# A change to a kernel

A Trainium2 kernel in raw Bass. Each change is traced through the code before it is run; then its result is given, and at the end why.

## The inputs

From the reference program:

~~~python
kernel_name = 'mk_conv_seq_d4_conv_nchw64_578b1a'
~~~

The reference program's inputs, by name, type and shape:

~~~text
x: float32 [4, 64, 64, 64]
L0_conv_dwh_w: float32 [64, 1, 3, 1]
L0_conv_dwh_b: float32 [64]
L0_conv_dww_w: float32 [64, 1, 1, 3]
L0_conv_dww_b: float32 [64]
L0_conv_conv_w: float32 [64, 64, 1, 1]
L0_conv_conv_b: float32 [64]
L0_conv_bn_g: float32 [64]
L0_conv_bn_b: float32 [64]
L0_conv_bn_m: float32 [64]
L0_conv_bn_v: float32 [64]
L0_conv_ln_g: float32 [64]
L0_conv_ln_b: float32 [64]
L0_conv_in_proj_w: float32 [256, 64]
L0_conv_convd_w: float32 [128, 1, 4]
L0_conv_convd_b: float32 [128]
L0_conv_x_proj_w: float32 [36, 128]
L0_conv_dt_proj_w: float32 [128, 4]
L0_conv_dt_proj_b: float32 [128]
L0_conv_A_log: float32 [128, 16]
L0_conv_Dp: float32 [128]
L0_conv_out_proj_w: float32 [64, 128]
L1_conv_hd_w: float32 [96, 64]
L1_conv_hm_in_w: float32 [384, 96]
L1_conv_hm_conv_w: float32 [192, 1, 4]
L1_conv_hm_conv_b: float32 [192]
L1_conv_hm_xproj_w: float32 [198, 192]
L1_conv_hm_dproj_w: float32 [192, 6]
L1_conv_hm_dproj_b: float32 [192]
L1_conv_hm_A_log: float32 [192, 96]
L1_conv_hm_D: float32 [192]
L1_conv_hm_out_w: float32 [96, 192]
L1_conv_hu_w: float32 [64, 96]
L1_conv_hn_gamma: float32 [64]
L1_conv_hn_beta: float32 [64]
L1_conv_hn_mean: float32 [64]
L1_conv_hn_var: float32 [64]
L1_conv_wd_w: float32 [96, 64]
L1_conv_wm_in_w: float32 [384, 96]
L1_conv_wm_conv_w: float32 [192, 1, 4]
L1_conv_wm_conv_b: float32 [192]
L1_conv_wm_xproj_w: float32 [198, 192]
L1_conv_wm_dproj_w: float32 [192, 6]
L1_conv_wm_dproj_b: float32 [192]
L1_conv_wm_A_log: float32 [192, 96]
L1_conv_wm_D: float32 [192]
L1_conv_wm_out_w: float32 [96, 192]
L1_conv_wu_w: float32 [64, 96]
L1_conv_wn_gamma: float32 [64]
L1_conv_wn_beta: float32 [64]
L1_conv_wn_mean: float32 [64]
L1_conv_wn_var: float32 [64]
L2_conv_w1: float32 [32, 64, 3, 3]
L2_conv_b1: float32 [32]
L2_conv_w2: float32 [9, 32, 1, 1]
L2_conv_b2: float32 [9]
L3_conv_in_proj_w: float32 [256, 64]
L3_conv_conv_w: float32 [128, 4]
L3_conv_conv_b: float32 [128]
L3_conv_x_proj_w: float32 [36, 128]
L3_conv_dt_proj_w: float32 [128, 4]
L3_conv_dt_proj_b: float32 [128]
L3_conv_A_log: float32 [128, 16]
L3_conv_D: float32 [128]
L3_conv_out_proj_w: float32 [64, 128]
L3_conv_proj_w: float32 [64, 64]
L3_conv_proj_b: float32 [64]
L3_conv_ln_g: float32 [64]
L3_conv_ln_b: float32 [64]
~~~

## The kernel

This version passes the check below. Parts that the changes do not touch are left out, as marked.

~~~python
from contextlib import ExitStack
import numpy as np
import concourse.bass as bass
from concourse import mybir
F32 = mybir.dt.float32
BF16 = mybir.dt.bfloat16
ALU = mybir.AluOpType
ACT = mybir.ActivationFunctionType
AX_X = mybir.AxisListType.X
B, C, H, W = 4, 64, 64, 64
L = H * W
NT = B * L
TOK = 512
ROWS = TOK // W
# ... lines 15 to 17 left out
HIST = 3
SLOT = HIST + TOK
PADR = 2 * H + 3
PADW = W + 2
# ... lines 22 to 24 left out
DX = 192
NX = 96
RX = 6
EX = 96
JB = DX // 64
SEQ = 64
NSEQ = TOK // SEQ
TB = 2 * SEQ
JQ = DX // 16
# ... lines 34 to 40 left out
        def sb(name, shape):
            return ctx.enter_context(nc.sbuf_tensor("a_" + name, shape, F32))
# ... lines 43 to 53 left out
        ident = sb("ident", [128, 128])
        scale = sb("scale", [128, 1])
# ... lines 56 to 70 left out
        s_img = [sem(f"a_image_loaded{n}") for n in range(4)]
# ... lines 72 to 79 left out
        CHUNKS = [(0, 0, 2 * ROWS + 1), (0, 2 * ROWS + 1, 5 * ROWS + 1), (0, 5 * ROWS + 1, H), (1, 0, H)]
# ... lines 81 to 228 left out
def phase_mamba(nc, sem, ident_in, tag, w, u_s, res_s, out_s, reset, final):
    with ExitStack() as ctx:
        def sb(name, shape, dtype=F32):
            return ctx.enter_context(nc.sbuf_tensor(tag + name, shape, dtype))
# ... lines 233 to 236 left out
        ident = sb("ident", [128, 128])
# ... lines 238 to 269 left out
        sp = sb("softplus", [D, TOK])
# ... lines 271 to 285 left out
        pf = ps("pf", [128, TOK])
# ... lines 287 to 289 left out
        py = ps("py", [128, 2, TOK])
# ... lines 291 to 306 left out
        s_res = [sem(tag + "residual0"), sem(tag + "residual1")]
        s_ready, s_done, s_out = sem(tag + "ready"), sem(tag + "tile_done"), sem(tag + "stored")
# ... lines 309 to 312 left out
        s_bb, s_cb, s_a, s_c = (sem(tag + n) for n in ("b_bcast", "c_bcast", "decay", "c_copied"))
        s_b, s_h, s_g, s_y = (sem(tag + n) for n in ("dbx", "states", "c_times_h", "y_added"))
        s_clear, s_sel = sem(tag + "sel_cleared"), sem(tag + "sel_made")
        s_st, s_yz, s_o = (sem(tag + n) for n in ("state_kept", "gated", "out_proj"))
# ... lines 317 to 325 left out
        with nc.Block() as block:
# ... lines 327 to 574 left out
            def _(pool):
                tt = nc.gpsimd.tensor_tensor
# ... lines 577 to 611 left out
            def _(pe):
# ... lines 613 to 644 left out
                def add(i, p, n):
# ... lines 646 to 696 left out
                for n in range(NS - LAG, NS):
                    add(TILES - 1, 1, n)
# ... lines 699 to 705 stand in the diff
        def ps(name, shape):
            return ctx.enter_context(nc.psum_tensor(tag + name, shape, F32))
        ident = sb("ident", [128, 128])
        tri = sb("tri", [128, TB])
        mask = sb("mask", [128, JB * TB])
# ... lines 711 to 742 left out
        pieces = sb("pieces", [128, 3, JB * TB], BF16)
        bct = sb("bct", [128, 2, 2 * 2 * NX])
        lt = sb("lt", [128, 2, 2 * JQ, TB], BF16)
        cbuf = sb("cbuf", [128, 2, 16, DX])
        rbuf = sb("rbuf", [128, 2, 16, DX])
# ... lines 748 to 757 stand in the diff
        pf = ps("pf", [128, 512])
        s_w, s_prep, s_wps, s_aexp, s_ac = (sem(tag + n) for n in ("weights", "prep_step", "weight_product", "a_exp", "a_step"))
        s_go, s_xt, s_pd = sem(tag + "prepared"), sem(tag + "input"), sem(tag + "pieces_stored")
        s_pad, s_clip, s_asel, s_dec = (sem(tag + n) for n in ("input_cleared", "a_clipped", "a_pieces", "decay_made"))
        s_lt = [sem(tag + "pieces_loaded0"), sem(tag + "pieces_loaded1")]
        s_ff, s_fe = sem(tag + "front_full"), sem(tag + "front_free")
        s_th, s_tz, s_act, s_ln, s_dt, s_sf, s_sfx = (sem(tag + n) for n in ("sig_x", "sig_z", "act_step", "log", "dt",
                                                                            "prefix", "suffix"))
        s_p1, s_rest, s_p2, s_pc = (sem(tag + n) for n in ("piece1", "piece_rest", "piece2", "piece3"))
        s_dx, s_dxt, s_e, s_c, s_r = (sem(tag + n) for n in ("dx", "dx_turned", "exponents", "c_made", "ratio_made"))
        s_x, s_z, s_wd, s_add, s_tr = (sem(tag + n) for n in ("products", "sums", "weighted", "added", "tree"))
# ... lines 769 to 775 stand in the diff
        TURNS = (NT2 - 2) // BODY
        TERM_S = (0, 0, 0, 1, 1, 1, 2, 2)
        TERM_A = (0, 1, 2, 0, 1, 2, 0, 1)
        Y_AT, O_AT, X_AT, DT_AT, BC_AT, Z_AT = 2, 3, 4, 5, 6, 7
        Y_SLOTS = {8: (0, 1), 9: (2, 3), 10: (4,), 11: (5,)}
# ... lines 781 to 791 stand in the diff
            return i >> bits if isinstance(i, int) else (i >> bits).with_bounds(min_val=0, max_val=1)
        def bodies(eng):
            yield 0, 0, 0, True, False
            with eng.Fori(0, TURNS) as m:
                for k in range(1, BODY + 1):
# ... lines 797 to 803 stand in the diff
        inT = raw[0:EX, 128:128 + 2 * DX]
        outw2 = raw[0:EX, 512:512 + 2 * DX].rearrange("e (j g d) -> e j g d", j=JB, g=2)
        upT = raw[0:EX, 1024:1024 + C]
        xpr2 = raw[0:RX, 1280:1280 + 2 * DX].rearrange("r (j g d) -> r j g d", j=JB, g=2)
        dtT = raw[0:RX, 1792:1792 + DX]
# ... lines 809 to 819 left out
        with nc.Block() as block:
            @block.sync
            def _(sp):
                def ld(dst, src):
                    sp.dma_start(dst, src).then_inc(s_w, 16)
                ld(ident[:], ident_in)
                for i in range(8):
                    ld(am[16 * i:16 * i + 16].rearrange("p (m n) -> p m n", n=NX),
                       w["alog"].rearrange("(m d) n -> d m n", d=16))
                for g in range(2):
                    q = slice(64 * g, 64 * g + 64)
                    ld(cols[q], w["cols"].rearrange("(j d) n -> d j n", j=JB))
# ... lines 832 to 838 stand in the diff
                        q = slice(64 * g, 64 * g + 64)
                        src = x_s[:, g * HT * TOK:(g + 1) * HT * TOK].rearrange("c (b h w) -> c b h w", b=2, w=W)
                        if vertical:
                            src = src[:, bass.ds(b2, 1), :, bass.ds(row, NSEQ)].squeeze(1)
                            dst = xt3[q, HIST:HIST + SEQ, half * NSEQ:(half + 1) * NSEQ]
                        else:
                            src = src[:, bass.ds(b2, 1), bass.ds(row, NSEQ), :].squeeze(1)
                            dst = xt3[q, half * NSEQ:(half + 1) * NSEQ, HIST:HIST + SEQ]
                        sp.dma_start(dst, src).then_inc(s_xt, 16)
# ... lines 848 to 870 stand in the diff
                v = nc.vector
                k = [0]
                def step(ins):
                    k[0] += 1
# ... lines 875 to 886 stand in the diff
                step(v.memset(consts[:], 1e-5))
# ... lines 888 to 916 left out
                for j in range(JB):
                    for g in range(2):
                        q = slice(64 * g, 64 * g + 64)
                        v.tensor_copy(wo[q, j, q], pz[q, 0, j * 64:j * 64 + 64])
                dve.wait_ge(s_aexp, 1)
# ... lines 922 to 928 stand in the diff
                    step(v.tensor_scalar(am, am, 5.0, None, ALU.min))
# ... lines 930 to 936 left out
                    v.scalar_tensor_tensor(asel, around, pick[:, 2:3], asel, ALU.mult, ALU.add).then_inc(s_asel, 1)
# ... lines 938 to 941 left out
                def make_xc(F, q):
                    dve.wait_ge(s_th, F + 1)
                    v.tensor_tensor(xc[:, q].rearrange("p j t -> p (j t)"), pf[:, 0:JB * TB], th[:],
                                    ALU.mult).then_inc(s_fe, 1)
                def prefix(F):
                    dve.wait_ge(s_dt, F + 1)
                    v.tensor_tensor_scan(sf[:], mask[:], dt[:], 0.0, ALU.mult, ALU.add).then_inc(s_sf, 1)
                def make_gate(F, q):
                    dve.wait_ge(s_tz, F + 1)
                    v.tensor_tensor(gate[:, q], pf[:, 0:JB * TB], th[:], ALU.mult).then_inc(s_fe, 1)
# ... lines 952 to 955 left out
                def product(T, par, P, bc_done):
# ... lines 957 to 960 left out
                    if P == 0:
                        dve.wait_ge(s_dxt, T + 1)
                        dve.wait_ge(s_fe, bc_done)
                    if P % 8 == 0:
                        dve.wait_ge(s_c, T * GRP + 3 * ch + 3)
# ... lines 966 to 971 left out
                    for m in range(2):
                        ins = v.scalar_tensor_tensor(
                            xr[:, P % 3, m * DX:(m + 1) * DX], cbuf[:, ch % 2, (n + m) % 16, :],
                            bct[:, par, g * 2 * NX + n + m:g * 2 * NX + n + m + 1], pdx[:, g * DX:(g + 1) * DX],
                            ALU.mult, ALU.mult)
                    ins.then_inc(s_x, 1)
                def dx_copy(F):
# ... lines 979 to 999 stand in the diff
                a_pieces()
# ... lines 1001 to 1035 left out
            def _(act):
# ... lines 1037 to 1066 left out
                def sig_z(f):
                    act.wait_ge(s_ff, f + 1)
                    a.activation(th[:], pf[:, 0:JB * TB], ACT.Sigmoid).then_inc(s_tz, 1)
                def parts(f):
                    act.wait_ge(s_ff, f + 1)
                    a.activation(ab[:], pf[:, 0:JB * TB], ACT.Abs).then_inc(s_act, 1)
                    a.activation(rl[:], pf[:, 0:JB * TB], ACT.Relu).then_inc(s_fe, 1)
# ... lines 1074 to 1078 left out
                def bc_copy(f, q):
                    act.wait_ge(s_ff, f + 1)
                    a.activation(bct[:, q], pf[:, 0:4 * NX], ACT.Copy).then_inc(s_fe, 1)
                def piece1(F):
                    act.wait_ge(s_sfx, F + 1)
                    if not (isinstance(F, int) and F == 0):
                        act.wait_ge(s_pd, F * 96)
                    a.activation(pieces[:, 0], sfx[:], ACT.Copy).then_inc(s_p1, 1)
                def piece2(F):
                    act.wait_ge(s_rest, F + 1)
                    a.activation(pieces[:, 1], rest[:], ACT.Copy).then_inc(s_p2, 1)
# ... lines 1090 to 1097 stand in the diff
                        a.activation(to[:], pf[:, 0:TB], ACT.Identity, bias=bsc[:, 1:2],
                                     scale=bsc[:, 0:1]).then_inc(s_fe, 1)
                def c_group(T, ch, j, free):
                    G = 3 * ch + j
                    if free:
                        act.wait_ge(s_z, T * PAIRS + 8 * ch - 8)
                    act.wait_ge(s_e, T * GRP + 2 * GRP + G + 1)
# ... lines 1105 to 1123 stand in the diff
                        act.wait_ge(s_fe, bc_done)
                    for P in mine[part:] if part == len(CUTS) - 1 else mine[part:part + 1]:
                        g, n, i = P // 48, (P % 48) * 2, SCALED.index(P)
                        if not start or i >= RING:
                            act.wait_ge(s_z, T * PAIRS + (SCALED[i - RING] + 1 if i >= RING else
                                                          SCALED[i - RING] + 1 - PAIRS))
                        for m in range(2):
                            ins = a.activation(tb[:, i % RING, m, :], tri[:], ACT.Copy,
                                               scale=bct[:, q, g * 2 * NX + n + m:g * 2 * NX + n + m + 1])
                        ins.then_inc(s_tb, 1)
                def r_group(T, ch, j, free):
                    G = 3 * ch + j
                    if free:
                        act.wait_ge(s_wd, T * PAIRS + 8 * ch - 6)
                    a.activation(rbuf[:, ch % 2, :, 64 * j:64 * j + 64].rearrange("p n (b d) -> p b n d", b=2),
                                 pe_e[:, G % 2 * 2:G % 2 * 2 + 2, :].rearrange("p b (n d) -> p b n d", d=32),
                                 ACT.Sigmoid, bias=R_BIAS, scale=-1.0).then_inc(s_r, 1)
# ... lines 1141 to 1150 left out
                for d in range(13, 16):
                    last = a.activation(decay[:, :, :, d], asel.rearrange("p (m n) -> p m n", n=NX), ACT.Identity,
                                        scale=low4[:, d:d + 1])
                last.then_inc(s_dec, 1)
                for j in range(2):
# ... lines 1156 to 1166 stand in the diff
                    for ch in range(12):
                        if ch == 11:
                            if last:
                                break
                            TT, nx, free, slot, ready = F, 0, True, q, base + BC_AT + 1
                        else:
                            TT, nx, free, slot, ready = T, ch + 1, not (first and ch == 0), par, None
                        fresh = first and ch == 0
# ... lines 1175 to 1182 left out
                        if not last:
# ... lines 1184 to 1186 left out
                                bc_copy(base + BC_AT, q)
                            if ch == 7:
# ... lines 1189 to 1195 stand in the diff
                            if ch == 3:
                                sig_x(base + X_AT)
# ... lines 1198 to 1205 left out
            def _(pool):
                tt = nc.gpsimd.tensor_tensor
                pool.wait_ge(s_go, 1)
                def steps(F):
                    pool.wait_ge(s_ln, F + 1)
                    tt(dt[:], rl[:], ab[:], ALU.subtract).then_inc(s_dt, 1)
# ... lines 1212 to 1222 left out
                def remainder(F):
                    pool.wait_ge(s_p1, F + 1)
                    tt(rest[:], sfx[:], pieces[:, 0], ALU.subtract).then_inc(s_rest, 1)
# ... lines 1226 to 1253 stand in the diff
                        pool.wait_ge(s_ff, T * 6 + Y_AT + 1)
                    tt(yb[:, :, g, :], sm[:, g, 0].rearrange("p (j d) -> p j d", j=JB),
                       sm[:, g, 1].rearrange("p (j d) -> p j d", j=JB), ALU.add).then_inc(s_add, 1)
# ... lines 1257 to 1261 left out
                for d in range(11, 13):
                    last = nc.gpsimd.tensor_scalar(decay[:, :, :, d], asel.rearrange("p (m n) -> p m n", n=NX),
                                                   low4[:, d:d + 1], None, ALU.mult)
                last.then_inc(s_dec, 1)
                for T, par, half, first, last in bodies(pool):
# ... lines 1267 to 1281 stand in the diff
                                make_dx(F, q)
                            if U == 26:
                                suffix(F)
                            if U == 29:
                                remainder(F)
# ... lines 1287 to 1293 stand in the diff
                pe.wait_ge(s_w, 16 * NW)
                t.matmul(pe_e[:, 0, 0:2 * DX], down2, inT, start=True, stop=True).then_inc(s_wps, 1)
                for kk in range(JB):
                    t.matmul(pe_e[:, 1 + kk, 0:DX], xpr2[:, kk].rearrange("r g d -> r (g d)"), dtT, start=True,
# ... lines 1298 to 1301 left out
                pe.wait_ge(s_go, 1)
                def front_bias(f, row):
                    if not (isinstance(f, int) and f == 0):
                        pe.wait_ge(s_fe, f)
# ... lines 1306 to 1335 left out
                def gate_proj(F, f, j):
                    if j == 0:
                        pe.wait_ge(s_fe, f)
# ... lines 1339 to 1346 left out
                def turn_dx(F, used):
                    pe.wait_ge(s_dx, F + 1)
                    if used is not None:
                        pe.wait_ge(s_x, used)
                    for j in range(JB):
                        mm = t.matmul(pdx[:, 0:2 * DX].rearrange("p (g e) -> p g e", g=2)[:, :, 64 * j:64 * j + 64],
                                      dx[:, j, :], ident[:].rearrange("p (g e) -> p g e", g=2), start=True, stop=True)
                    mm.then_inc(s_dxt, 1)
                def turn_y(T, q, f, k):
# ... lines 1356 to 1362 stand in the diff
                    else:
                        mm = t.matmul(dst, yb[:, j].rearrange("p g d -> p (g d)"), ident[:], start=False, stop=True)
                        if k == 2 * JB - 1:
                            mm.then_inc(s_ff, 1)
                def out_proj(f, j):
                    if j == 0:
                        pe.wait_ge(s_fe, f)
# ... lines 1370 to 1372 left out
                def fill(T, par, ch, j, b):
                    G = 3 * ch + j
                    if b == 0:
                        pe.wait_ge(s_r, T * GRP + G + 1)
                    g, n0 = ch // 6, ch % 6 * 16
                    for h in range(2):
                        m = j * 4 + 2 * b + h
                        dst = pe_e[:, G % 2 * 2 + b, :].rearrange("p (n d) -> p n d", d=32)[:, :, 16 * h:16 * h + 16]
                        mm = t.matmul(dst, lt[:, par, g * JQ + m, :], decay[:, m, n0:n0 + 16, :], start=True, stop=True)
                    if b == 1:
                        mm.then_inc(s_e, 1)
# ... lines 1384 to 1419 left out
                for T, par, half, first, last in bodies(pe):
                    F, q = T + 1, 1 - par
                    base = T * 6
                    for P in range(PAIRS):
                        ch, at = P // 8, P % 8
# ... lines 1425 to 1459 left out
                                gate_proj(F, base + Z_AT, P - 51)
                for k in range(2 * JB):
# ... lines 1462 to 1468 stand in the diff
        def ps(name, shape):
# ... lines 1470 to 1475 stand in the diff
        w2T = sb("w2T", [2 * MID, K9])
        w2 = sb("w2", [2 * MID, 2, K9])
# ... lines 1478 to 1486 left out
        sm = sb("sm", [128, BLK * 2])
# ... lines 1488 to 1498 left out
        s_w, s_prep, s_go = sem("f_weights"), sem("f_prep_step"), sem("f_prepared")
        s_h, s_h1, s_h2, s_l, s_lx = sem("f_conv1"), sem("f_biased"), sem("f_leaky"), sem("f_logits"), sem("f_shifted")
        s_d, s_ex, s_nw, s_t = sem("f_softmax_step"), sem("f_exp"), sem("f_weights_negated"), sem("f_transposed")
# ... lines 1502 to 1507 stand in the diff
            if isinstance(i, int):
                return i // TPB * (H + 1) + i % TPB * ROWS
            return (i >> 3).with_bounds(min_val=0, max_val=1) * (H + 1) + (i & 7) * ROWS
# ... lines 1511 to 1517 left out
            yield HT - 1, 1, (HT - 1) // 2, False, False
# ... lines 1519 to 1530 stand in the diff
                        i = m * 2 + p
                        sp.wait_ge(s_sum, i * (K9 - 1) + 2 * (K9 - 1))
                        for g in range(2):
                            q = slice(g * C, (g + 1) * C)
                            t = m * 2 + p + g * HT
                            sp.dma_start(x_s[:, bass.ds(t * TOK, TOK)], ot[q, p, :]).then_inc(s_out[p], 16)
# ... lines 1537 to 1540 left out
                sp.dma_start(slots_s[:, 0, 0:HIST], zero[:]).then_inc(s_edge, 16)
# ... lines 1542 to 1545 left out
            def _(dve):
                v = nc.vector
                k = [0]
                def step(ins):
# ... lines 1550 to 1555 stand in the diff
                v.memset(sel[:], 0.0)
# ... lines 1557 to 1573 left out
                def shifted(T):
                    dve.wait_ge(s_l, T + 1)
                    v.tensor_tensor(lg[:], pl[:, 0:BLK * 2 * K9].rearrange("p (m n) -> p m n", n=K9),
                                    b2r[:].unsqueeze(1).broadcast_to([128, BLK * 2, K9]), ALU.add).then_inc(s_d, 1)
# ... lines 1578 to 1591 left out
                def spread(T):
                    if not (isinstance(T, int) and T == 0):
                        dve.wait_ge(s_t, T)
                    v.tensor_scalar(lg[:, :, CENTER:CENTER + 1], lg[:, :, CENTER:CENTER + 1], 2.0, None,
                                    ALU.add).then_inc(s_nw, 1)
# ... lines 1597 to 1606 left out
                def product(T, n):
                    dve.wait_ge(s_wb, T * K9 + n + 1)
                    dve.wait_ge(s_sum, T * (K9 - 1) + max(n, 1))
                    v.tensor_tensor(pr[:, n, :].rearrange("p (r c) -> p r c", c=W),
                                    pw[:, n % 3, :].rearrange("p (r c) -> p r c", c=W),
                                    acc[:, bass.ds(row(T) + n // 3, ROWS), n % 3:n % 3 + W], ALU.mult).then_inc(s_pr, 1)
# ... lines 1613 to 1615 left out
                spread(0)
# ... lines 1617 to 1622 stand in the diff
                        if more and n == 1:
# ... lines 1624 to 1634 left out
            def _(act):
                a = nc.scalar
                act.wait_ge(s_w, 16 * NW)
                act.wait_ge(s_go, 1)
                def biased(T):
# ... lines 1640 to 1642 left out
                    a.activation(h1[:], ph[0:2 * MID, :], ACT.Identity, bias=b1[:]).then_inc(s_h1, 1)
# ... lines 1644 to 1668 left out
            def _(pool):
                tt = nc.gpsimd.tensor_tensor
# ... lines 1671 to 1680 left out
            def _(pe):
# ... lines 1682 to 1707 left out
                def spread(T, p, n):
                    if n == 0:
                        pe.wait_ge(s_wt, T + 1)
                    if n >= 3 or not (isinstance(T, int) and T == 0):
# ... lines 1712 to 1723 stand in the diff
                        spread(T, p, n)
# ... lines 1725 to 1731 left out
def build(nc, ins, out):
    seq_s = nc.dram_tensor("seq_s", [C, NT], F32).ap()
    hn_s = nc.dram_tensor("hn_s", [C, TILES + 1, SLOT], F32).ap()
    first_s = nc.dram_tensor("first_s", [C, NT], F32).ap()
# ... lines 1736 to 1741 stand in the diff
    def run(phase, *args, **kw):
        with nc.cleanup_on_exit():
# ... lines 1744 to 1753 stand in the diff
    def cc(*xs):
        return np.ascontiguousarray(np.concatenate([x.reshape(x.shape[0], -1) for x in xs], axis=1))
    t = np.ascontiguousarray
    out = {"x": t(a["x"].transpose(1, 0, 2, 3).reshape(C, NT)), "ident": np.eye(128, dtype=np.float32)}
# ... lines 1758 to 1795 left out
def kernel(**inputs):
# ... lines 1797 to 1799 left out
    arrays, ins = {}, {}
    for name, a in layouts(inputs).items():
        arrays[f"in_{name}"] = a
        ins[name] = nc.dram_tensor(f"in_{name}", a.shape, mybir.dt.from_np(a.dtype), kind="ExternalInput").ap()
# ... lines 1804 to 1808 left out
~~~

## The check

Each version is built for the chip and then run in the instruction-level simulator with its race detector on. The run must end, and the outputs must be finite and agree with the reference within bounds. A version can fail by a data race, a semaphore race, a deadlock, NaN or inf, wrong values, a read of memory that it has not written, or a refusal by the build. The simulator fills memory that was never written with NaN and refuses most reads of bytes that still belong to an earlier tile. The race detector takes semaphore waits and drains, with what follows from them, as order. Queue order serves between TensorE's matmuls and transposes, except in the row-tile case below; on another engine it does not order a compute instruction's write after an earlier compute instruction's read, whatever the distance. It also counts as data races, when nothing orders them, two engines on one PSUM bank and 32-partition quadrant, reads included; two matmuls from different row tiles of one tiling mode into one bank and quadrant; and two Pool instructions in which different Q7 cores both read or both write the same 16 partitions, the cores being counted from each operand's start partition. A wait on an engine's compute instruction covers its earlier compute instructions. Most reads of SBUF or PSUM bytes last written under another tensor's name are refused, padding included.

## Change 1, to the kernel above

~~~diff
--- before.py
+++ after.py
@@ -699,7 +699,7 @@
                 out_proj(TILES - 1, 1)
                 if final:
                     variance(TILES - 1, 1)
-def phase_axis(nc, sem, ident_in, tag, w, x_s, pd_s, acc, vertical):
+def phase_axis(nc, sem, ident_in, tag, w, x_s, pd_s, acc_s, vertical):
     with ExitStack() as ctx:
         def sb(name, shape, dtype=F32):
             return ctx.enter_context(nc.sbuf_tensor(tag + name, shape, dtype))
@@ -748,10 +748,16 @@
         xr = sb("xr", [128, 3, 2 * DX])
         wr = sb("wr", [128, 3, 4, DX])
         sm = sb("sm", [128, 2, 4, DX])
-        tb = sb("tb", [128, 4, 2, TB])
+        held = sb("held", [128, 2, 8, DX])
+        sent = sb("sent", [128, 2, 8, DX])
+        tb = sb("tb", [128, 6, 2, TB])
         yb = sb("yb", [128, JB, 2, 64])
         yz = th[:].rearrange("p (j t) -> p j t", j=JB)
-        to = sb("to", [128, TB])
+        if vertical:
+            stage = sb("stage", [128, H, 16])
+        else:
+            to = sb("to", [128, TB])
+            image = sb("image", [128, 2, TB])
         pe_e = ps("pe_e", [128, 4, 512])
         pz = ps("pz", [128, 2, 512])
         pdx = ps("pdx", [128, 512])
@@ -769,7 +775,9 @@
         s_r0, s_res = sem(tag + "residual_step"), sem(tag + "residual")
         s_xs = sem(tag + "columns_copied")
         s_tb = sem(tag + "scaled_triangle")
-        s_cb, s_xo, s_dxs = sem(tag + "c_times_b"), sem(tag + "other_products"), sem(tag + "dx_copied")
+        s_xo, s_dxs = sem(tag + "other_products"), sem(tag + "dx_copied")
+        s_da = sem(tag + "block_accumulated")
+        s_img, s_st = sem(tag + "image_loaded"), sem(tag + "image_stored")
         PAIRS, GRP, UN = 96, 36, 24
         NT2 = NT // (2 * TB)
         BODY = 6
@@ -781,11 +789,23 @@
         X_SLOTS = {20: (0,), 21: (1,), 22: (2,), 23: (3,), 24: (4, 5), 25: (6, 7), 26: (8,), 27: (9,), 28: (10,), 29: (11,)}
         DT_SLOTS = {33: (0, 1), 34: (2,), 35: (3,), 36: (4,), 37: (5,), 38: (6,), 39: (7,), 40: (8,)}
         BC_SLOTS = {44: (0,), 45: (1,), 46: (2,), 47: (3,), 48: (4, 5)}
-        OTHER = [P for P in range(PAIRS) if P % 8 == 7 or P % 16 == 11]
-        WIDE = [P for P in range(PAIRS) if P % 8 in (1, 5) or P % 16 == 3 or P in (26, 74)]
-        SCALED = WIDE
-        NS2, RING = len(SCALED), 4
+        OTHER = [P for P in range(4, PAIRS) if P % 8 in (3, 7) or P % 16 == 13]
+        WIDE = [P for P in range(PAIRS) if P % 2 == 1 and P not in OTHER]
+        SCALED = [P for P in range(PAIRS) if P % 2 == 1]
+        NS2, RING = len(SCALED), 6
         OWN = PAIRS - len(OTHER)
+        SENT = (0, 2, 4, 6, 8)
+        KEPT = [u for u in range(UN) if u // 2 not in SENT]
+        LATE = KEPT[-2]
+        ADD_NO, NA = {}, 0
+        for u in KEPT[1:]:
+            NA += 1
+            ADD_NO[u] = NA
+            if u == LATE:
+                NA += 2
+                HELD_NO = NA
+        NA += 1
+        ND = len(SENT) - 1
         def own(P):
             return sum(1 for k in range(P) if k not in OTHER)
         def upper(i, bits):
@@ -797,7 +817,7 @@
                     yield m * BODY + k, k % 2, m * (BODY // 2) + (k + 1) // 2, False, False
             for T in range(TURNS * BODY + 1, NT2):
                 yield T, T % 2, (T + 1) // 2, False, T == NT2 - 1
-        CUTS = (0, 1)
+        CUTS = (0, 1, 2)
         raw = cbuf[:].rearrange("p a n d -> p (a n d)")
         raw2 = rbuf[:].rearrange("p a n d -> p (a n d)")
         down2 = raw[0:EX, 0:128]
@@ -832,7 +852,9 @@
                     ld(bn[q], w["bn"])
                     ld(brow[:, :, q], w["rows"].rearrange("r (j d) -> j r d", j=JB))
                 def place(tile):
-                    return (0, 0) if isinstance(tile, int) else (sp.snap(upper(tile, 3)), sp.snap((tile & 7) * NSEQ))
+                    if isinstance(tile, int):
+                        return tile >> 3, (tile & 7) * NSEQ
+                    return sp.snap(upper(tile, 3)), sp.snap((tile & 7) * NSEQ)
                 def load_x(at, half):
                     b2, row = at
                     for g in range(2):
@@ -848,23 +870,60 @@
                 sp.wait_ge(s_pad, 1)
                 load_x(place(0), 0)
                 sp.wait_ge(s_go, 1)
-                with sp.Fori(0, NT2 // 8) as m:
+                def val(x):
+                    return x if isinstance(x, int) else sp.snap(x)
+                def store_columns(G):
+                    sp.wait_ge(s_fe, val(G * 24 + 4 * 6 + O_AT + 1))
+                    ring = G % 2 * 8 if isinstance(G, int) else sp.snap((G & 1) * 8)
+                    cols4 = acc_s.rearrange("p (b h w) -> p b h w", b=2, w=W)
+                    sp.dma_start(cols4[:, bass.ds(val(upper(G, 3)), 1), :, bass.ds(val((G & 7) * 8), 8)].squeeze(1),
+                                 stage[:, :, bass.ds(ring, 8)]).then_inc(s_st, 16)
+                def load_image(T, p):
+                    if not (isinstance(T, int) and T < 2):
+                        sp.wait_ge(s_st, val(T * 16 - 16))
+                    sp.dma_start(image[:, p, :], acc_s[:, bass.ds(val(T * TB), TB)]).then_inc(s_img, 16)
+                def store_image(T, p):
+                    sp.wait_ge(s_res, val(T + 2))
+                    sp.dma_start(acc_s[:, bass.ds(val(T * TB), TB)], image[:, p, :]).then_inc(s_st, 16)
+                def feed(m, k):
+                    F = m * 8 + k
+                    made, stored, used = val(F + 1), val(F * 96 + 96), val(F * GRP + GRP)
+                    sp.wait_ge(s_pc, made)
+                    for g in range(2):
+                        for i in range(3):
+                            sp.dma_start(pd_s[i, g * DX:(g + 1) * DX, :].rearrange("(j d) t -> d j t", j=JB),
+                                         pieces[64 * g:64 * g + 64, i].rearrange("p (j t) -> p j t", j=JB)
+                                         ).then_inc(s_pd, 16)
+                    if k in (2, 6):
+                        load_x(place(m * 2 + 1 if k == 2 else (m * 2 + 2) & 15), 1 if k == 2 else 0)
+                    sp.wait_ge(s_pd, stored)
+                    sp.wait_ge(s_e, used)
+                    for i in range(8):
+                        sp.dma_start(lt[16 * i:16 * i + 16, k % 2],
+                                     pd_s[TERM_S[i]].rearrange("(m d) t -> d m t", d=16)).then_inc(s_lt[k % 2], 16)
+                    if vertical:
+                        if k == 5:
+                            store_columns(m * 2)
+                        if k == 1 and not isinstance(m, int):
+                            store_columns(m * 2 - 1)
+                    else:
+                        if not (isinstance(F, int) and F < 2):
+                            store_image(F - 2, k % 2)
+                        if not (isinstance(F, int) and F < 1):
+                            load_image(F - 1, 1 - k % 2)
+                for k in range(8):
+                    feed(0, k)
+                with sp.Fori(0, NT2 // 8 - 1) as m:
                     for k in range(8):
-                        F = m * 8 + k
-                        made, stored, used = sp.snap(F + 1), sp.snap(F * 96 + 96), sp.snap(F * GRP + GRP)
-                        sp.wait_ge(s_pc, made)
-                        for g in range(2):
-                            for i in range(3):
-                                sp.dma_start(pd_s[i, g * DX:(g + 1) * DX, :].rearrange("(j d) t -> d j t", j=JB),
-                                             pieces[64 * g:64 * g + 64, i].rearrange("p (j t) -> p j t", j=JB)
-                                             ).then_inc(s_pd, 16)
-                        if k in (2, 6):
-                            load_x(place(m * 2 + 1 if k == 2 else (m * 2 + 2) & 15), 1 if k == 2 else 0)
-                        sp.wait_ge(s_pd, stored)
-                        sp.wait_ge(s_e, used)
-                        for i in range(8):
-                            sp.dma_start(lt[16 * i:16 * i + 16, k % 2],
-                                         pd_s[TERM_S[i]].rearrange("(m d) t -> d m t", d=16)).then_inc(s_lt[k % 2], 16)
+                        feed(m + 1, k)
+                if vertical:
+                    store_columns(NT2 // 4 - 1)
+                    sp.wait_ge(s_st, 16 * (NT2 // 4 + 2))
+                else:
+                    store_image(NT2 - 2, 0)
+                    load_image(NT2 - 1, 1)
+                    store_image(NT2 - 1, 1)
+                    sp.wait_ge(s_st, 16 * NT2)
                 sp.wait_ge(s_xt, 32 * (NT2 // 4 + 1))
             @block.vector
             def _(dve):
@@ -875,12 +934,6 @@
                     ins.then_inc(s_prep, 1)
                     dve.wait_ge(s_prep, k[0])
                 v.memset(xt[:], 0.0).then_inc(s_pad, 1)
-                if vertical:
-                    for r in (0, H + 1, 2 * H + 2):
-                        v.memset(acc[:, r, :], 0.0)
-                    for c in (0, W + 1):
-                        for r in (1, H + 2):
-                            v.memset(acc[:, r:r + H, c], 0.0)
                 for big in (inw, inz, wdt, wbc, wo):
                     v.memset(big[:], 0.0)
                 v.memset(mask[:], 1.0)
@@ -922,7 +975,8 @@
                 step(v.tensor_tensor(bsc[:, 0:1], bsc[:, 3:4], bn[:, 0:1], ALU.mult))
                 step(v.tensor_tensor(bsc[:, 2:3], bn[:, 2:3], bsc[:, 0:1], ALU.mult))
                 step(v.tensor_tensor(bsc[:, 1:2], bn[:, 1:2], bsc[:, 2:3], ALU.subtract))
-                for m, (s, n) in enumerate([(s_r, 2), (s_wd, 2), (s_add, UN), (s_res, 1), (s_e, 2 * GRP), (s_go, 1)]):
+                primed = [(s_r, 2), (s_wd, 2), (s_add, NA), (s_st, 32) if vertical else (s_res, 1), (s_e, 2 * GRP), (s_go, 1)]
+                for m, (s, n) in enumerate(primed):
                     v.memset(mark[:, m:m + 1], 0.0).then_inc(s, n)
                 def a_pieces():
                     dve.wait_ge(s_aexp, 2)
@@ -979,21 +1033,43 @@
                     if not (isinstance(F, int) and F == 0):
                         dve.wait_ge(s_xo, F * len(OTHER))
                     v.tensor_copy(dxs[:].rearrange("p g d -> p (g d)"), pdx[:, 0:2 * DX]).then_inc(s_dxs, 1)
+                def place(g, u, at):
+                    if u in KEPT:
+                        i = KEPT.index(u)
+                        return sm[:, g, at, :] if i == 0 else wr[:, i % 3, at, :]
+                    k, at = SENT.index(u // 2), u % 2 * 4 + at
+                    return held[:, g, at, :] if k == 0 else sent[:, k % 2, at, :]
+                def room(T, g, u):
+                    done = T * 2 * NA + g * NA
+                    if u in KEPT:
+                        i = KEPT.index(u)
+                        if i == 0:
+                            dve.wait_ge(s_add, done)
+                        elif i > 3:
+                            dve.wait_ge(s_add, done + NA + ADD_NO[KEPT[i - 3]])
+                        else:
+                            before = max(n for n in range(1, len(KEPT)) if n % 3 == i % 3)
+                            dve.wait_ge(s_add, done + ADD_NO[KEPT[before]])
+                        return
+                    k, first = SENT.index(u // 2), isinstance(T, int) and T == 0
+                    if u % 2 == 1:
+                        return
+                    if k == 0:
+                        if not first:
+                            dve.wait_ge(s_add, done - NA + HELD_NO)
+                    elif not (first and g == 0 and k < 3):
+                        dve.wait_ge(s_da, T * 32 * ND + (g * ND + k - 2) * 16)
                 def weighted(T, par, P):
                     g, n = P // 48, (P % 48) * 2
                     ch, u = P // 8, (P % 48) // 2
                     if P % 8 == 0:
                         dve.wait_ge(s_r, T * GRP + 3 * ch + 5)
-                    if P % 2 == 0:
-                        held = {0: 0, 1: UN - 2, 2: UN - 1, 3: UN - 1}.get(u, UN + u - 3)
-                        if not (isinstance(T, int) and T == 0 and g == 0 and u == 0):
-                            dve.wait_ge(s_add, T * 2 * UN + g * UN + held)
+                    if P % 2 == 0 and not (isinstance(T, int) and T == 0 and g == 0 and u == KEPT[0]):
+                        room(T, g, u)
                     dve.wait_ge(s_z, T * PAIRS + P + 1)
                     for m in range(2):
-                        at = (P % 2) * 2 + m
-                        dst = sm[:, g, at, :] if u == 0 else wr[:, u % 3, at, :]
                         ins = v.scalar_tensor_tensor(
-                            dst, pz[:, P % 2, m * DX:(m + 1) * DX],
+                            place(g, u, (P % 2) * 2 + m), pz[:, P % 2, m * DX:(m + 1) * DX],
                             bct[:, par, g * 2 * NX + NX + n + m:g * 2 * NX + NX + n + m + 1],
                             rbuf[:, ch % 2, (n + m) % 16, :], ALU.mult, ALU.mult)
                     ins.then_inc(s_wd, 1)
@@ -1090,8 +1166,9 @@
                 def out(T, f):
                     act.wait_ge(s_ff, f + 1)
                     if vertical:
-                        rows = acc[:, bass.ds(1 + upper(T, 5) * (H + 1), H), bass.ds(1 + (T & 31) * 2, 2)]
-                        a.activation(rows.rearrange("p h w -> p w h"), pf[:, 0:TB].rearrange("p (w h) -> p w h", h=H),
+                        act.wait_ge(s_st, (T >> 2) * 16 + 16)
+                        a.activation(stage[:, :, bass.ds((T & 7) * 2, 2)].rearrange("p h w -> p w h"),
+                                     pf[:, 0:TB].rearrange("p (w h) -> p w h", h=H),
                                      ACT.Identity, bias=bsc[:, 1:2], scale=bsc[:, 0:1]).then_inc(s_fe, 1)
                     else:
                         act.wait_ge(s_res, T + 1)
@@ -1105,19 +1182,6 @@
                     a.activation(cbuf[:, ch % 2, :, 64 * j:64 * j + 64].rearrange("p n (b d) -> p b n d", b=2),
                                  pe_e[:, G % 2 * 2:G % 2 * 2 + 2, :].rearrange("p b (n d) -> p b n d", d=32),
                                  ACT.Sigmoid, bias=C_BIAS).then_inc(s_c, 1)
-                def scale_c(T, q, ch, bc_done):
-                    for P in OTHER:
-                        if P // 8 != ch:
-                            continue
-                        g, n = P // 48, (P % 48) * 2
-                        act.wait_ge(s_c, T * GRP + 3 * ch + 3)
-                        if bc_done is not None:
-                            act.wait_ge(s_fe, bc_done)
-                        for m in range(2):
-                            c = cbuf[:, ch % 2, (n + m) % 16, :]
-                            ins = a.activation(c, c, ACT.Identity,
-                                               scale=bct[:, q, g * 2 * NX + n + m:g * 2 * NX + n + m + 1])
-                        ins.then_inc(s_cb, 1)
                 def triangles(T, q, ch, part, bc_done, start=False):
                     mine = [P for P in SCALED if P // 8 == ch]
                     if part == 0 and bc_done is not None:
@@ -1156,11 +1220,11 @@
                     c_group(0, 0, j, False)
                 for j in range(2):
                     r_group(0, 0, j, False)
-                for part in CUTS:
+                for part in CUTS[0:2]:
                     triangles(0, 0, 0, part, 3, True)
                 c_group(0, 0, 2, False)
                 r_group(0, 0, 2, False)
-                scale_c(0, 0, 0, 3)
+                triangles(0, 0, 0, 2, None, True)
                 for T, par, half, first, last in bodies(act):
                     F, q = T + 1, 1 - par
                     base = T * 6
@@ -1189,7 +1253,7 @@
                                 piece1(F)
                         c_group(TT, nx, 2, False)
                         r_group(TT, nx, 2, False)
-                        scale_c(TT, slot, nx, ready)
+                        triangles(TT, slot, nx, 2, None, fresh)
                         if not last:
                             if ch == 0 and vertical:
                                 columns(F, 4 if first else base + 2)
@@ -1226,28 +1290,40 @@
                 def piece3(F):
                     pool.wait_ge(s_p2, F + 1)
                     tt(pieces[:, 2], rest[:], pieces[:, 1], ALU.subtract).then_inc(s_pc, 1)
-                def residual(T, f):
+                def residual(T, p, f):
                     slot = (T & 7) * 2
                     pool.wait_ge(s_fe, f + 1)
                     to3 = to[:].rearrange("p (s l) -> p s l", l=SEQ)
                     tt(to3, to3, xt3[:, bass.ds(slot, 2), HIST:HIST + SEQ], ALU.add).then_inc(s_r0, 1)
                     pool.wait_ge(s_r0, T + 1)
-                    image = acc[:, bass.ds(1 + upper(T, 5) * (H + 1) + (T & 31) * 2, 2), 1:1 + W]
-                    tt(image, image, to3, ALU.add).then_inc(s_res, 1)
+                    pool.wait_ge(s_img, T * 16 + 16)
+                    tt(image[:, p, :], image[:, p, :], to[:], ALU.add).then_inc(s_res, 1)
                 def add(T, g, u):
+                    i, k = KEPT.index(u), SENT.index(u // 2 - 1) if u // 2 - 1 in SENT else 0
+                    if u % 2 == 0 and k > 1:
+                        pool.wait_ge(s_da, T * 32 * ND + (g * ND + k - 1) * 16)
                     pool.wait_ge(s_wd, T * PAIRS + g * 48 + 2 * u + 4)
-                    if u > 1:
-                        pool.wait_ge(s_add, T * 2 * UN + g * UN + UN + u - 1)
-                    tt(sm[:, g], sm[:, g], wr[:, u % 3], ALU.add).then_inc(s_add, 1)
+                    if i > 1:
+                        pool.wait_ge(s_add, T * 2 * NA + g * NA + NA + ADD_NO[u] - 1)
+                    tt(sm[:, g], sm[:, g], wr[:, i % 3], ALU.add).then_inc(s_add, 1)
+                def send(T, g, k):
+                    nc.gpsimd.dma_start(held[:, g].rearrange("p a d -> p (a d)"),
+                                        sent[:, k % 2].rearrange("p a d -> p (a d)"),
+                                        accum_op=ALU.add).then_inc(s_da, 16)
+                def add_held(T, g):
+                    pool.wait_ge(s_da, T * 32 * ND + (g + 1) * ND * 16)
+                    for n in range(2):
+                        pool.wait_ge(s_add, T * 2 * NA + g * NA + NA + HELD_NO - 2 + n)
+                        tt(sm[:, g], sm[:, g], held[:, g, 4 * n:4 * n + 4], ALU.add).then_inc(s_add, 1)
                 def product(T, P):
                     g, n, ch = P // 48, (P % 48) * 2, P // 8
                     if P == OTHER[0]:
                         pool.wait_ge(s_dxs, T + 1)
-                    pool.wait_ge(s_cb, T * len(OTHER) + OTHER.index(P) + 1)
+                    pool.wait_ge(s_c, T * GRP + 3 * ch + 3)
                     c2 = cbuf[:, ch % 2, n % 16:n % 16 + 2, :]
                     tt(c2, c2, dxs[:, g:g + 1, :].broadcast_to([128, 2, DX]), ALU.mult).then_inc(s_xo, 1)
                 def tree(T, g):
-                    pool.wait_ge(s_add, T * 2 * UN + g * UN + 2 * UN - 1)
+                    pool.wait_ge(s_add, T * 2 * NA + g * NA + 2 * NA - 1)
                     tt(sm[:, g, 0:2], sm[:, g, 0:2], sm[:, g, 2:4], ALU.add).then_inc(s_tr, 1)
                     pool.wait_ge(s_tr, T * 2 + g + 1)
                     if not (isinstance(T, int) and T == 0):
@@ -1267,15 +1343,19 @@
                     F, q = T + 1, 1 - par
                     for U in range(48):
                         g, u = U // UN, U % UN
-                        if u > 0:
+                        if u in KEPT[1:]:
                             add(T, g, u)
+                        if u % 2 == 0 and u // 2 - 1 in SENT[1:]:
+                            send(T, g, SENT.index(u // 2 - 1))
                         for P in OTHER:
                             if (P - 7) // 2 == U:
                                 product(T, P)
+                        if u == LATE:
+                            add_held(T, g)
                         if u == UN - 1:
                             tree(T, g)
                         if U == 10 and not first and not vertical:
-                            residual(T - 1, T * 6 + O_AT)
+                            residual(T - 1, 1 - par, T * 6 + O_AT)
                         if not last:
                             if U == 24:
                                 steps(F)
@@ -1287,7 +1367,7 @@
                             if U == 31:
                                 piece3(F)
                 if not vertical:
-                    residual(NT2 - 1, (NT2 - 1) * 6 + X_AT + 1)
+                    residual(NT2 - 1, 1, (NT2 - 1) * 6 + X_AT + 1)
             @block.tensor
             def _(pe):
                 t = nc.tensor
@@ -1356,7 +1436,7 @@
                     j = k // 2
                     if k == 0:
                         pe.wait_ge(s_fe, f)
-                        pe.wait_ge(s_add, T * 2 * UN + 3 * UN)
+                        pe.wait_ge(s_add, T * 2 * NA + 3 * NA)
                     dst = pf[:, j * TB:(j + 1) * TB]
                     if k % 2 == 0:
                         t.matmul(dst, diag_d[:, j, :], xc[:, q, j, :], start=True, stop=False)
@@ -1462,7 +1542,7 @@
                     turn_y(NT2 - 1, 1, (NT2 - 1) * 6 + X_AT, k)
                 for j in range(JB):
                     out_proj((NT2 - 1) * 6 + X_AT + 1, j)
-def phase_filter(nc, sem, ident_in, w, acc, x_s, slots_s):
+def phase_filter(nc, sem, ident_in, w, acc_s, x_s, slots_s):
     with ExitStack() as ctx:
         def sb(name, shape, dtype=F32):
             return ctx.enter_context(nc.sbuf_tensor("f_" + name, shape, dtype))
@@ -1470,6 +1550,7 @@
             return ctx.enter_context(nc.psum_tensor("f_" + name, shape, F32))
         MID, K9, BLK, REP = C // 2, 9, TOK // 128, 32
         CENTER = K9 // 2
+        acc = sb("acc", [128, PADR, PADW])
         ident = sb("ident", [128, 128])
         w1T = sb("w1T", [128, K9, MID])
         w1 = sb("w1", [128, K9, 2, MID])
@@ -1502,6 +1583,8 @@
         s_hi, s_rest, s_mid, s_wt = sem("f_high"), sem("f_rest"), sem("f_middle"), sem("f_weights_split")
         s_wb, s_pr, s_sum = sem("f_weight_bcast"), sem("f_product"), sem("f_summed")
         s_out, s_edge = [sem("f_stored0"), sem("f_stored1")], sem("f_edge_stored")
+        s_img = [sem(f"f_image_loaded{n}") for n in range(3)]
+        CHUNKS = [(0, 0, 2 * ROWS + 1), (0, 2 * ROWS + 1, H), (1, 0, H)]
         NW = 1 + 2 * 3 + 1
         OUTS = 6
         def row(i):
@@ -1519,12 +1602,20 @@
         with nc.Block() as block:
             @block.sync
             def _(sp):
+                image = acc_s.rearrange("p (b h w) -> p b h w", b=2, w=W)
+                def load_rows(n):
+                    b2, lo, hi = CHUNKS[n]
+                    r = 1 + b2 * (H + 1)
+                    sp.dma_start(acc[:, r + lo:r + hi, 1:1 + W], image[:, b2, lo:hi, :]).then_inc(s_img[n], 16)
+                load_rows(0)
                 sp.dma_start(ident[:], ident_in).then_inc(s_w, 16)
                 for g in range(2):
                     sp.dma_start(w1T[g * C:(g + 1) * C], w["w1T"]).then_inc(s_w, 16)
                     sp.dma_start(w2T[g * MID:(g + 1) * MID], w["w2T"]).then_inc(s_w, 16)
                     sp.dma_start(b1[g * MID:(g + 1) * MID], w["b1"]).then_inc(s_w, 16)
                 sp.dma_start(b2r[:], w["b2"].partition_broadcast(128)).then_inc(s_w, 16)
+                load_rows(1)
+                load_rows(2)
                 sp.wait_ge(s_go, 1)
                 with sp.Fori(0, HT // 2) as m:
                     for p in range(2):
@@ -1550,6 +1641,11 @@
                     k[0] += 1
                     ins.then_inc(s_prep, 1)
                     dve.wait_ge(s_prep, k[0])
+                for r in (0, H + 1, 2 * H + 2):
+                    v.memset(acc[:, r, :], 0.0)
+                for c in (0, W + 1):
+                    for r in (1, H + 2):
+                        v.memset(acc[:, r:r + H, c], 0.0)
                 v.memset(w1[:], 0.0)
                 v.memset(zero[:], 0.0)
                 v.memset(nw[:], 0.0)
@@ -1617,6 +1713,8 @@
                 leaky(1)
                 remainder(0, 0)
                 low(0, 0)
+                for n in range(3):
+                    dve.wait_ge(s_img[n], 16)
                 for T, p, half, more, behind in tiles(dve):
                     for n in range(K9):
                         product(T, n)
@@ -1712,12 +1810,15 @@
                         pe.wait_ge(s_pr, T * K9 + n - 2)
                     t.matmul(pw[:, n % 3, :], sel[:, n].rearrange("p g c -> p (g c)"), wt[:, p, :], start=True,
                              stop=True).then_inc(s_wb, 1)
+                pe.wait_ge(s_img[0], 16)
                 for n in range(K9):
                     conv(0, n)
                 logits(0)
                 for n in range(K9):
                     conv(1, n)
                 turned(0)
+                for n in (1, 2):
+                    pe.wait_ge(s_img[n], 16)
                 TAPS = ((0,), (1,), (2, 3), (4, 5), (6,), (7,), (8,), (), ())
                 for T, p, half, more, behind in tiles(pe):
                     for n in range(K9):
@@ -1736,6 +1837,7 @@
     filt_s = nc.dram_tensor("filt_s", [C, NT], F32).ap()
     slots_s = nc.dram_tensor("slots_s", [C, TILES + 1, SLOT], F32).ap()
     pieces_s = nc.dram_tensor("pieces_s", [3, 2 * DX, TB], BF16).ap()
+    acc_s = nc.dram_tensor("acc_s", [2 * C, 2 * L], F32).ap()
     ident = ins["ident"]
     def part(prefix):
         return {k[len(prefix):]: v for k, v in ins.items() if k.startswith(prefix)}
@@ -1744,10 +1846,9 @@
             phase(nc, lambda name: nc.alloc_semaphore(name=name), *args, **kw)
     run(phase_conv_norm, ident, ins, ins["x"], seq_s, hn_s)
     run(phase_mamba, ident, "m0_", part("M0_"), hn_s, seq_s, first_s, reset=True, final=False)
-    with nc.sbuf_tensor("acc", [128, PADR, PADW], F32) as acc:
-        run(phase_axis, ident, "h_", part("H_"), first_s, pieces_s, acc, vertical=True)
-        run(phase_axis, ident, "w_", part("W_"), first_s, pieces_s, acc, vertical=False)
-        run(phase_filter, ident, part("F_"), acc, filt_s, slots_s)
+    run(phase_axis, ident, "h_", part("H_"), first_s, pieces_s, acc_s, vertical=True)
+    run(phase_axis, ident, "w_", part("W_"), first_s, pieces_s, acc_s, vertical=False)
+    run(phase_filter, ident, part("F_"), acc_s, filt_s, slots_s)
     run(phase_mamba, ident, "m3_", part("M3_"), slots_s, filt_s, out, reset=False, final=True)
 def layouts(inputs):
     a = {k: np.asarray(v) for k, v in inputs.items()}
~~~

### Trace

1. Hunks in order.
- `phase_axis` takes DRAM `acc_s`.
- Adds SBUF `held`, `sent`, `stage` or `to`/`image`; `tb` grows to 6 slots.
- Drops `s_cb`; adds `s_da`, `s_img`, `s_st`.
- `OTHER`, `SCALED`, `RING`, `SENT`, `KEPT`, `ADD_NO`, `NA`, `ND` are redefined; `CUTS` gets three parts.
- The sync block gets `store_columns`, `load_image`, `store_image`, a peeled `feed(0, k)` and a tail.
- Vector: `acc` memsets leave, priming changes, `place`/`room` pick destinations.
- Scalar: `out` writes `stage`; `scale_c` goes; triangles have a third part.
- Pool: `residual` uses `image`; `add`, `send`, `add_held`, `product`, `tree` are recounted.
- TensorE: the `turn_y` wait uses `NA`.
- `phase_filter` owns `acc`, loads it in three chunks, and waits on `s_img[n]`.
- `build` makes `acc_s` in DRAM.

2. Constants. NT = 16384 and TB = 128, so NT2 = 64 and TURNS = 10; bodies run T = 0, 1..60, 61, 62, 63. `OTHER` has 11 + 12 + 6 = 29 entries, all odd. `KEPT` = 2,3,6,7,10,11,14,15,18,19,20,21,22,23; LATE = 22. `ADD_NO` runs 3→1 to 22→12, HELD_NO = 14, 23→15, NA = 16, ND = 4.

3. Space. The shared `acc` frees 131*66*4 = 34,584 bytes per partition in this phase. `held` and `sent` take 12,288 each, `tb` grows by 2,048, `stage` takes 4,096. The sum is below what was freed. In the filter phase `acc` has the same size as before.

4. Do the add counts balance? Per group Pool makes 13 adds from `KEPT[1:]`, 2 in `add_held`, and the `yb` add after `tree`: 16 = NA. `tree` waits for T*32 + g*16 + 31, which is the primed 16 plus 15 adds. `add_held` at g = 0, T = 0 waits for 16 + 12 = 28, then 29; the adds through u = 22 give 28. `add(23)` waits 16 + 14 = 30. `turn_y` waits T*32 + 48, both groups done. These agree.

5. Can two accumulating DMAs into `held` overlap, which the Trainium skill's DMA page says loses additions? `send` for k = 2 comes at u = 10, after `add(10)` waited `(g*4 + 1)*16` on `s_da`, the completion of k = 1. At k = 3 and k = 4 the wait grows to 2 and 3 sends. For k = 1, at u = 6, the previous group's `add_held` waited for all four. The initial `held` contents come from u = 0,1 (k = 0), written by Vector before u = 4,5, and Pool's `s_wd` wait before the send covers them. The sends are serial.

6. `sent` slot reuse: k = 3 uses slot 1, which k = 1 used; `room` waits `(g*4 + 1)*16`, exactly that send. k = 1 of the next group waits `(g*4 - 1)*16`, through the previous k = 3. The slot is free by that wait.

7. Triangles: each `ch` has four odd P, cut as one, one and two. `tb` slot i waits for `SCALED[i - 6] + 1`, or the previous T's entry. Ring and size are both 6. The TensorE consumer lines are left out.

8. `stage` ring, vertical. `out(T)` writes columns `(T & 7) * 2` and waits `(T >> 2)*16 + 16`. For T = 8: 48 = primed 32 plus store 0. The slot arithmetic is right. Which DMA supplies the 16, though? Before store 1 only outs 4..7 are needed, and those wait for just 32. So store 0 can still be in flight when store 1 is issued, and ScalarE's wait for 48 can take increments of store 1. The DMA page warns of this: two DMAs in flight on one semaphore. That is a possible semaphore race, dependent on how the detector treats the pair.

9. `image`, horizontal: `load_image(T)` waits `T*16 - 16` straight after `store_image(T - 1)` was issued, so the same shape appears. Loads themselves are serial, because each store waits for a residual that waited for the load. Parities match: F - 2 uses k%2, F - 1 uses 1 - k%2.

10. `store_columns(G)` waits `s_fe` at `G*24 + 4*6 + O_AT + 1`, with O_AT = 3. `s_fe` counts releases of `pf` uses numbered f. For G = 0 the value is 28: use f = 27 is body 4's `base + O_AT`, where the output of tile 3 leaves. For G = 7 it is 168 + 28 = 196, body 32's f = 195. Both stand for a real use.

11. And G = 15, called after the loop as `store_columns(NT2 // 4 - 1)`? The value is 360 + 24 + 3 + 1 = 388, use f = 387 of body 64. Bodies end at T = 63. The last tile does not leave at a body's O_AT: the tail has `turn_y(NT2 - 1, 1, (NT2 - 1) * 6 + X_AT, k)` with f = 382 and `out_proj((NT2 - 1) * 6 + X_AT + 1, j)` with f = 383.

12. Can `s_fe` nevertheless reach 388? It is not in `primed`. The initial fronts use f = 0..3 (`triangles(... 3, True)`, `columns(F, 4 if first ...)`), body 0 uses 4..7, body 1 starts its Y use at 8. Each body owns six uses and each user adds one: `make_xc`, `parts`, `bc_copy`, `make_gate`, the gated Y and `out`. Body 63 makes only Y and O, 380 and 381. The tail adds 382 and 383, so the final count is 384. The horizontal `residual(NT2 - 1, 1, (NT2 - 1) * 6 + X_AT + 1)` also waits for 384 as the last one. No printed line adds four more, and TensorE's `wait_ge(s_fe, f)` for each f would be meaningless if increments ran ahead. SP therefore waits for 388 for ever.

13. Do the other engines rescue it? They end their streams with `s_fe` at 384, while the block cannot finish with SP waiting. The vertical phase comes first, so the horizontal pass and filter never start.

14. Filter, briefly. Vector's border memsets and the image loads touch disjoint cells: rows 1..64 and 66..129, columns 1..64, against rows 0, 65, 130 and columns 0, 65. TensorE waits `s_img[0]` before conv 0 and the rest before the loop. Chunk 0 has rows through 16 of the image, and conv(1) reads up to padded row 17, which it covers. The border memsets precede the `s_go` chain on Vector.

15. Weighing. The missing four counts in the last `store_columns` are certain on every schedule. The single `s_st` for overlapping stores is a real hazard and would appear earlier in time, but whether it is reported is uncertain. The expected result is a hang in the vertical phase, with SP at `s_fe >= 388` and the semaphore at 384.

Verdict before the run: it deadlocks (chance of passing: 4 in 100).

### Result

The version deadlocked.

~~~text
DeadlockException: Deadlock detected!
simulate(): machine quiescent with 5 timeline(s) still parked — deadlock:
  The program has branches, so an instruction said to be still to come may never run.
  Core 0: SP is stuck at I-5662 (DMACopy, kernel.py:879): h_front_free (Sem115) is 384 and must be >= 388. Everything found on this core that adds to it has run; DVE I-12546 (TensorTensor, kernel.py:1008) is the last in program order.
  Core 0: PL is stuck at I-29494 (EventSemaphore, just before kernel.py:1845): barrier_Pool_Activation_PE_DVE_SP_gather (Sem96) is 3 and must be >= 4. SP I-29491 (Drain, just after kernel.py:879) would add 1, but comes 3 instructions after I-5662, where SP is stuck; 28 more instructions would add to it.
  Core 0: ACT is stuck at I-29486 (EventSemaphore, just after kernel.py:1170): barrier_Pool_Activation_PE_DVE_SP_release (Sem97) is 0 and must be >= 1. PL I-29495 (EventSemaphore, just before kernel.py:1845) would add 4, but comes 1 instruction after I-29494, where PL is stuck; 7 more instructions would add to it.
  Core 0: DVE is stuck at I-29490 (EventSemaphore, just after kernel.py:1008): barrier_Pool_Activation_PE_DVE_SP_release (Sem97) is 0 and must be >= 1. PL I-29495 (EventSemaphore, just before kernel.py:1845) would add 4, but comes 1 instruction after I-29494, where PL is stuck; 7 more instructions would add to it.
  ... the rest is left out
~~~

## Trying a fix

Steps 11 and 12 found this: SP, stuck at `h_front_free` 384 against 388, is in the tail's `store_columns(NT2 // 4 - 1)`, whose last `out` is use 383. The patch also orders consecutive stores on `s_st`, the hazard of steps 8 and 9; the message is cut.

~~~diff
--- before.py
+++ after.py
@@ -873,6 +873,7 @@
                 def val(x):
                     return x if isinstance(x, int) else sp.snap(x)
-                def store_columns(G):
-                    sp.wait_ge(s_fe, val(G * 24 + 4 * 6 + O_AT + 1))
+                def store_columns(G, end=4 * 6 + O_AT + 1):
+                    sp.wait_ge(s_fe, val(G * 24 + end))
+                    sp.wait_ge(s_st, val(G * 16 + 32))
                     ring = G % 2 * 8 if isinstance(G, int) else sp.snap((G & 1) * 8)
                     cols4 = acc_s.rearrange("p (b h w) -> p b h w", b=2, w=W)
@@ -880,9 +881,9 @@
                                  stage[:, :, bass.ds(ring, 8)]).then_inc(s_st, 16)
                 def load_image(T, p):
-                    if not (isinstance(T, int) and T < 2):
-                        sp.wait_ge(s_st, val(T * 16 - 16))
                     sp.dma_start(image[:, p, :], acc_s[:, bass.ds(val(T * TB), TB)]).then_inc(s_img, 16)
                 def store_image(T, p):
                     sp.wait_ge(s_res, val(T + 2))
+                    if not (isinstance(T, int) and T == 0):
+                        sp.wait_ge(s_st, val(T * 16))
                     sp.dma_start(acc_s[:, bass.ds(val(T * TB), TB)], image[:, p, :]).then_inc(s_st, 16)
                 def feed(m, k):
@@ -918,5 +919,5 @@
                         feed(m + 1, k)
                 if vertical:
-                    store_columns(NT2 // 4 - 1)
+                    store_columns(NT2 // 4 - 1, 4 * 6)
                     sp.wait_ge(s_st, 16 * (NT2 // 4 + 2))
                 else:
~~~

The last column store now waits for 360 + 24 = 384, which the tail's `out` supplies. Each store also waits for all earlier ones: 32 + 16G vertically, 16T horizontally, counts that stores already issued supply. Before load T, the store of T - 1 has waited 16T - 16, so the moved wait still guards `image`. The horizontal pass and the filter have not run yet and may hide another fault; that is the main risk. Chance of passing: 77 in 100.

The patched version passed the check.

The run confirms the tail's 384 as a cure on this check; a chip was not tried. The two `s_st` waits were not tested alone and add more order than shown to be needed. "the hazard of steps 8 and 9" is too strong: SP already waits for later `s_pd` counts between two stores of the loop.

## Why change 1 failed

A wait for a cumulative count can end only if the instructions that exist supply that count; the rule comes from the code's arithmetic and the message. Before the change SP had no such wait: ScalarE wrote the vertical output straight into `acc` in SBUF. A chip would hang too (not run): the Trainium skill's page on debugging hangs lists unsatisfiable semaphore waits as a cause.

The trace in hindsight. The forecast of the change was right, and by the real cause. Steps 11 and 12 decided it, and both hold. Step 15 goes too far in calling the shared `s_st` a real hazard, since steps 8 and 9 leave out the `s_pd` waits that SP makes between two stores of the loop. Recounting gives NA = 16, 29 entries in `OTHER`, 30,720 bytes of named growth against 34,584 freed, and 196 for G = 7.

Step 12 rested partly on left-out users of `pf`; the printed 384 settles that count. Step 7 left the TensorE reader of `tb` open, and step 14 leaned on left-out preparation lines; the pass settles both for this check.

The doubt of step 9 is not settled by the runs: the first stopped at the hang, before the horizontal pass, and the patched version orders the stores by `s_st` as well. The Trainium skill's DMA page warns about two DMAs in flight on one semaphore, but it also says that an increment lands only after every earlier write from its DMA engine, and SP waits for the full `s_pd` count of later DMAs. Whether that warning applies to the unpatched stores on a chip is therefore not shown.

To carry over. When a wait on a cumulative count is added to a software-pipelined loop, on any engine, evaluate it for the last trip separately: a peeled tail may skip uses that the steady formula counts, so compare it with the final total of the semaphore.
